# Reworked tail division and its range check for the last attention head, with an identity tile and a split first input load

A Trainium2 kernel in Tile, reviewed for correctness before it was run.

## The reference

~~~python
import numpy as np
import jax
import jax.numpy as jnp
def _softmax(x, axis=-1):
    return jax.nn.softmax(x, axis=axis)
def _gelu(x):
    return jax.nn.gelu(x, approximate=True)
def _silu(x):
    return jax.nn.silu(x)
def _sigmoid(x):
    return jax.nn.sigmoid(x)
def _layernorm(x, axis=-1, eps=1e-5):
    m = jnp.mean(x, axis=axis, keepdims=True)
    v = jnp.var(x, axis=axis, keepdims=True)
    return (x - m) / jnp.sqrt(v + eps)
def _scatter_add(tgt, idx, src, axis=0):
    return tgt.at[idx].add(src)
def _segment_sum(src, seg, n):
    return jax.ops.segment_sum(src, seg, n)
kernel_name = 'mk_conv_seq_d1_conv_nchw512_10f044'
def setup_inputs(seed: int = 0):
    np.random.seed(seed)
    _w = jnp.asarray
    def _rec_inputs():
        import jax
        import jax.numpy as jnp
        _gk = jax.random.key(seed)
        x = 7.22e-05 + 1 * jax.random.normal(jax.random.fold_in(_gk, 1), (16, 512, 32, 32), jnp.float32)
        return x
    x = _rec_inputs()
    def _L0_conv_setup():
        import jax, jax.numpy as jnp
        import numpy as np
        NUM_HEADS = 4
        NUM_GROUPS = 8
        EPS = 1e-05
        key = jax.random.key(seed)
        ks = jax.random.split(key, 4)
        b, c, h, w = (16, 512, 32, 32)
        x = jax.random.normal(ks[0], (b, c, h, w), dtype=jnp.float32)
        norm_gamma = jnp.ones((c,), dtype=jnp.float32)
        norm_beta = jnp.zeros((c,), dtype=jnp.float32)
        qkv_w = jax.random.normal(ks[1], (3 * c, c), dtype=jnp.float32) * c ** (-0.5)
        qkv_b = jnp.zeros((3 * c,), dtype=jnp.float32)
        proj_w = jax.random.normal(ks[2], (c, c), dtype=jnp.float32) * c ** (-0.5)
        proj_b = jnp.zeros((c,), dtype=jnp.float32)
        return {'x': x, 'norm_gamma': norm_gamma, 'norm_beta': norm_beta, 'qkv_w': qkv_w, 'qkv_b': qkv_b, 'proj_w': proj_w, 'proj_b': proj_b}
    _L0_conv_all = _L0_conv_setup()
    _L0_conv_in = {k: v for k, v in _L0_conv_all.items() if k in ('norm_gamma', 'norm_beta', 'qkv_w', 'qkv_b', 'proj_w', 'proj_b', )}
    del _L0_conv_all
    return {
        "x": x,
        "L0_conv_norm_gamma": _L0_conv_in["norm_gamma"],
        "L0_conv_norm_beta": _L0_conv_in["norm_beta"],
        "L0_conv_qkv_w": _L0_conv_in["qkv_w"],
        "L0_conv_qkv_b": _L0_conv_in["qkv_b"],
        "L0_conv_proj_w": _L0_conv_in["proj_w"],
        "L0_conv_proj_b": _L0_conv_in["proj_b"],
    }
def reference(x, L0_conv_norm_gamma, L0_conv_norm_beta, L0_conv_qkv_w, L0_conv_qkv_b, L0_conv_proj_w, L0_conv_proj_b):
    import jax
    import jax.numpy as jnp
    def _L0_conv_ref(x, norm_gamma, norm_beta, qkv_w, qkv_b, proj_w, proj_b):
        import jax, jax.numpy as jnp
        import numpy as np
        NUM_HEADS = 4
        NUM_GROUPS = 8
        EPS = 1e-05
        b, c, h, w = x.shape
        nh = NUM_HEADS
        dh = c // nh
        n = h * w
        xg = x.reshape(b, NUM_GROUPS, -1)
        mu = jnp.mean(xg, axis=-1, keepdims=True)
        var = jnp.var(xg, axis=-1, keepdims=True)
        xn = ((xg - mu) * jax.lax.rsqrt(var + EPS)).reshape(b, c, h, w)
        xn = xn * norm_gamma[:, None, None] + norm_beta[:, None, None]
        qkv = jnp.einsum('oc,bchw->bohw', qkv_w, xn) + qkv_b[:, None, None]
        q, k, v = jnp.split(qkv, 3, axis=1)
        def to_heads(t):
            return t.reshape(b, nh, dh, n).transpose(0, 1, 3, 2)
        q, k, v = (to_heads(q), to_heads(k), to_heads(v))
        scale = dh ** (-0.5)
        attn = jax.nn.softmax(jnp.einsum('bhnd,bhmd->bhnm', q, k) * scale, axis=-1)
        out = jnp.einsum('bhnm,bhmd->bhnd', attn, v)
        out = out.transpose(0, 1, 3, 2).reshape(b, c, h, w)
        out = jnp.einsum('oc,bchw->bohw', proj_w, out) + proj_b[:, None, None]
        return x + out
    def _gn(v, G=32, eps=1e-5):
        B_, C_, H_, W_ = v.shape
        g = v.reshape(B_, G, C_ // G, H_, W_)
        m = jnp.mean(g, axis=(2, 3, 4), keepdims=True)
        s = jnp.var(g, axis=(2, 3, 4), keepdims=True)
        return ((g - m) / jnp.sqrt(s + eps)).reshape(v.shape)
    def _ln_c(v, eps=1e-6):
        m = jnp.mean(v, axis=1, keepdims=True)
        s = jnp.var(v, axis=1, keepdims=True)
        return (v - m) / jnp.sqrt(s + eps)
    def _ln_t(v, eps=1e-5):
        m = jnp.mean(v, axis=-1, keepdims=True)
        s = jnp.var(v, axis=-1, keepdims=True)
        return (v - m) / jnp.sqrt(s + eps)
    def _to_tokens(v):
        B_, C_, H_, W_ = v.shape
        return v.reshape(B_, C_, H_ * W_).transpose(0, 2, 1)
    def _from_tokens(t, like):
        B_, C_, H_, W_ = like.shape
        return t.transpose(0, 2, 1).reshape(B_, C_, H_, W_)
    x = _L0_conv_ref(x, L0_conv_norm_gamma, L0_conv_norm_beta, L0_conv_qkv_w, L0_conv_qkv_b, L0_conv_proj_w, L0_conv_proj_b)
    return x
~~~

## The kernel before

This version passed the check below.

~~~python
import math
from contextlib import ExitStack
import concourse.bass as bass
import concourse.tile as tile
from concourse import mybir
from concourse.bass import ds, ts
from concourse.masks import make_identity
from concourse._compat import with_exitstack
F32 = mybir.dt.float32
I32 = mybir.dt.int32
AF = mybir.ActivationFunctionType
ALU = mybir.AluOpType
AX = mybir.AxisListType
P = 128
HEADS = 4
GROUPS = 8
EPS = 1e-5
BLK = 32
HALF = 512
LIMIT = 1e20
class Norm:
    def __init__(self, nc, gn, ps, avg, neghalf, gamma, beta, ncc, n, tag="acc"):
        self.tag = tag
        self.nc, self.gn, self.ps, self.avg, self.neghalf = nc, gn, ps, avg, neghalf
        self.gamma, self.beta, self.ncc, self.n = gamma, beta, ncc, n
    def chunk(self, mv, x, c):
        nc = self.nc
        st = self.gn.tile([P, self.n // HALF, 6], F32, tag="st", name="st")
        for h in range(self.n // HALF):
            nc.vector.bn_stats(st[:, h, :], x[:, ts(h, HALF)])
        nc.vector.bn_aggr(mv[:, c, :], st.rearrange("p h s -> p (h s)"))
    def group(self, mv):
        nc, gn, k = self.nc, self.gn, self.ncc
        mean = gn.tile([P, k], F32, tag="mean", name="mean")
        nc.vector.tensor_copy(mean, mv[:, :, 0])
        pm = self.ps.tile([P, HALF], F32, tag=self.tag, name="pm")
        nc.tensor.matmul(pm[:, :k], self.avg, mean, start=True, stop=True)
        d = gn.tile([P, k], F32, tag="d", name="d")
        nc.vector.tensor_sub(d, mean, pm[:, :k])
        d2 = gn.tile([P, k], F32, tag="d2", name="d2")
        nc.vector.tensor_mul(d2, d, d)
        v = gn.tile([P, k], F32, tag="vv", name="vv")
        nc.vector.tensor_add(v, d2, mv[:, :, 1])
        mu = gn.tile([P, k], F32, tag="mu", name="mu")
        nc.vector.tensor_copy(mu, pm[:, :k])
        pv = self.ps.tile([P, HALF], F32, tag=self.tag, name="pv")
        nc.tensor.matmul(pv[:, :k], self.avg, v, start=True, stop=True)
        ve = gn.tile([P, k], F32, tag="ve", name="ve")
        self.last = nc.vector.tensor_scalar_add(ve, pv[:, :k], EPS)
        rstd = gn.tile([P, k], F32, tag="rstd", name="rstd")
        nc.gpsimd.tensor_tensor(rstd, ve, self.neghalf, ALU.pow)
        sc = gn.tile([P, k], F32, tag="sc", name="sc")
        nc.vector.tensor_mul(sc, rstd, self.gamma)
        return mu, sc
    def shift(self, mu, sc):
        nc = self.nc
        t = self.gn.tile([P, self.ncc], F32, tag="t", name="t")
        nc.vector.tensor_mul(t, mu, sc)
        sh = self.gn.tile([P, self.ncc], F32, tag="sh", name="sh")
        nc.vector.tensor_sub(sh, self.beta, t)
        return sh
    def apply(self, xn, x, sc, sh, c, on_scalar):
        i = slice(c, c + 1)
        if on_scalar:
            self.nc.scalar.activation(xn, x, AF.Identity, bias=sh[:, i], scale=sc[:, i])
        else:
            self.nc.vector.tensor_scalar(xn, x, sc[:, i], sh[:, i], ALU.mult, ALU.add)
@with_exitstack
def attention_block(
    ctx: ExitStack,
    tc: tile.TileContext,
    x: bass.AP,
    gamma: bass.AP,
    beta: bass.AP,
    qkv_wT: bass.AP,
    qk_b: bass.AP,
    v_b: bass.AP,
    proj_wT: bass.AP,
    proj_b: bass.AP,
    out: bass.AP,
):
    nc = tc.nc
    B, C, N = x.shape
    NCC = C // P
    NH2 = N // HALF
    NB = N // P
    GC = C // GROUPS
    SCALE = 1.0 / math.sqrt(C // HEADS)
    assert C // HEADS == P and P % GC == 0 and GC % 32 == 0 and NCC == 4 and NH2 == 2
    dims = (B, C, N, NCC, NH2, NB, GC, SCALE)
    const = ctx.enter_context(tc.tile_pool(name="const", bufs=1))
    avg = const.tile([P, P], F32, name="avg")
    neghalf = const.tile([P, NCC], F32, name="neghalf")
    gamma_sb = const.tile([P, NCC], F32, name="gamma_sb")
    beta_sb = const.tile([P, NCC], F32, name="beta_sb")
    qkb_sb = const.tile([P, 2 * NCC], F32, name="qkb_sb")
    vb_sb = const.tile([P, NCC], F32, name="vb_sb")
    projb_sb = const.tile([P, NCC], F32, name="projb_sb")
    flag = const.tile([1, 1], I32, name="flag")
    consts = (avg, neghalf, gamma_sb, beta_sb, qkb_sb, vb_sb, projb_sb)
    sources = (gamma, beta, qkv_wT, qk_b, v_b, proj_wT, proj_b)
    with ExitStack() as fast:
        fast_path(fast, tc, x, sources, out, consts, flag, dims)
    redo = nc.values_load(flag[0:1, 0:1], min_val=0, max_val=1,
                          skip_runtime_bounds_check_because="a comparison's result: 0 or 1")
    with tc.If(redo > 0):
        with ExitStack() as general:
            general_path(general, tc, x, sources, out, consts, dims)
FACTORS = {
    1: ("a11", "b11"), 2: ("a12", "b21"), 3: ("s4", "b22"), 4: ("a22", "t4"),
    5: ("s1", "t1"), 6: ("s2", "t2"), 7: ("s3", "t3"),
}
SLOTS = {"a11": 0, "a12": 1, "a21": 2, "s3": 2, "a22": 3, "s1": 4, "s2": 5, "s4": 6}
KC = 2
Q = 256
OUTER = ((1, 5), (2, 6), (7, 4), (3,))
ORDER = (1, 2, 6, 5, 7, 4, 3)
def fast_path(ctx, tc, x, sources, out, consts, flag, dims):
    nc = tc.nc
    B, C, N, NCC, NH2, NB, GC, SCALE = dims
    gamma, beta, qkv_wT, qk_b, v_b, proj_wT, proj_b = sources
    avg, neghalf, gamma_sb, beta_sb, qkb_sb, vb_sb, projb_sb = consts
    HC = C // 2
    PAIRS = HEADS // 2
    DRAM, PSUM = bass.MemoryType.DRAM, bass.MemoryType.PSUM
    one = ctx.enter_context(tc.tile_pool(name="one", bufs=1))
    wpool = ctx.enter_context(tc.tile_pool(name="w", bufs=2))
    xpool = ctx.enter_context(tc.tile_pool(name="x", bufs=NCC))
    tpool = ctx.enter_context(tc.tile_pool(name="t", bufs=1))
    rpool = ctx.enter_context(tc.tile_pool(name="r", bufs=1))
    qkpool = ctx.enter_context(tc.tile_pool(name="qk", bufs=4))
    vpool = ctx.enter_context(tc.tile_pool(name="v", bufs=3))
    opool = ctx.enter_context(tc.tile_pool(name="o", bufs=HEADS + 1))
    ppool = ctx.enter_context(tc.tile_pool(name="p", bufs=3))
    lpool = ctx.enter_context(tc.tile_pool(name="l", bufs=1))
    upool = ctx.enter_context(tc.tile_pool(name="u", bufs=2))
    ypool = ctx.enter_context(tc.tile_pool(name="y", bufs=4))
    gn = ctx.enter_context(tc.tile_pool(name="gn", bufs=2))
    dpool = ctx.enter_context(tc.tile_pool(name="rows", bufs=4, space=DRAM))
    kept = ctx.enter_context(tc.tile_pool(name="kept", bufs=1, space=DRAM))
    ps_s = ctx.enter_context(tc.tile_pool(name="ps_s", bufs=2, space=PSUM))
    ps_o = ctx.enter_context(tc.tile_pool(name="ps_o", bufs=1, space=PSUM))
    ps_a = ctx.enter_context(tc.tile_pool(name="ps_a", bufs=2, space=PSUM))
    spans = one.tile([BLK, B * HEADS], F32, name="spans")
    ones = one.tile([BLK, 1], F32, name="ones")
    ones_sq = one.tile([P, P], F32, name="ones_sq")
    xs, xb, vs, qs, ks, os_, ob = {}, {}, {}, {}, {}, {}, {}
    mvs, scaled = {}, {}
    def load_x(b):
        for c in range(NCC):
            xs[b, c] = xpool.tile([P, N], F32, tag="x", name=f"x_{b}_{c}")
            for half in range(NH2 if b == 0 else 1):
                i = ts(half, HALF) if b == 0 else ds(0, N)
                nc.sync.dma_start(xs[b, c][:, i], x[b, ts(c, P), i])
    load_x(0)
    primer = one.tile([BLK, 1], F32, name="primer")
    nc.vector.memset(ones, 1.0)
    nc.scalar.activation(primer, ones, AF.Exp)
    nc.vector.memset(avg, 0.0)
    for g in range(P // GC):
        nc.vector.memset(avg[ts(g, GC), ts(g, GC)], 1.0 / GC)
    nc.vector.memset(neghalf, -0.5)
    nc.vector.memset(ones_sq, 1.0)
    for t, src in (
        (gamma_sb, gamma), (beta_sb, beta), (qkb_sb, qk_b), (vb_sb, v_b), (projb_sb, proj_b)
    ):
        nc.scalar.dma_start(t, src)
    norm = Norm(nc, gn, ps_a, avg, neghalf, gamma_sb, beta_sb, NCC, N, "y")
    def stats_chunk(b, c):
        if c == 0:
            mvs[b] = gn.tile([P, NCC, 2], F32, tag="mv", name=f"mv_{b}")
        norm.chunk(mvs[b], xs[b, c], c)
    def stats_group(b):
        mu, sc = norm.group(mvs.pop(b))
        scaled[b] = sc, norm.shift(mu, sc)
    def normalise(b, c, half):
        t = xs[b, c][:, ts(half, HALF)]
        sc, sh = scaled[b]
        norm.apply(t, t, sc, sh, c, b > 0 or c % 2 == 1)
    def halves(tiles, prefix):
        b = {
            f"b{r + 1}{h + 1}": [tiles[2 * r + k][:, ts(h, HALF)] for k in range(KC)]
            for r in range(2) for h in range(2)
        }
        b["t1"] = b["b12"]
        for n in ("t2", "t3", "t4"):
            b[n] = [
                tpool.tile([P, HALF], F32, tag=f"{prefix}{n}{k}", name=f"{prefix}{n}{k}")
                for k in range(KC)
            ]
        return b
    def sums_of_b(b, rows=(1, 2), chunks=range(KC)):
        def sub(o, i, j):
            for k in chunks:
                nc.vector.tensor_sub(b[o][k], b[i][k], b[j][k])
        if 1 in rows:
            sub("t1", "b12", "b11")
        if 2 in rows:
            sub("t2", "b22", "t1")
            sub("t3", "t2", "b11")
            sub("t4", "b21", "t2")
    def x_sums(b):
        xb[b] = halves([xs[b, c] for c in range(NCC)], "x")
        sums_of_b(xb[b])
    def o_blocks(b):
        ob[b] = halves([os_[b, h] for h in range(HEADS)], "o")
    def raw_blocks(site):
        if site == "proj":
            first, second = proj_wT[:, 0:HC], proj_wT[:, HC:C]
        else:
            first = qkv_wT[:, site * Q : (site + 1) * Q]
            second = qkv_wT[:, C + site * Q : C + (site + 1) * Q]
        return {
            "a11": first[: C // 2, :], "a12": first[C // 2 :, :],
            "a21": second[: C // 2, :], "a22": second[C // 2 :, :],
        }
    def load_block(dst, src):
        to = dst.rearrange("p (r k) d -> p r k d", k=KC)
        for k in range(KC):
            nc.sync.dma_start(
                to[:, :, k, :], src[ts(k, P), :].rearrange("p (r d) -> p r d", d=P)
            )
    stage, store = {}, {}
    for site in (*range(PAIRS), "proj"):
        for g, group in enumerate(OUTER):
            store[site, g] = kept.tile(
                [P, len(group), 7, P], F32, name=f"kept_{site}_{g}"
            )
    store["v"] = kept.tile([P, 7, KC, HC], F32, name="kept_v")
    store["last"] = kept.tile([P, 8, HALF], F32, name="kept_last")
    def stage_blocks(site):
        raw = raw_blocks(site)
        st = stage[site] = {}
        names = ("a11", "a12", "a21", "a22", "s1", "s2")
        if site == "proj":
            for n in names[:4]:
                st[n] = ypool.tile([P, HALF], F32, tag="y", name=f"st_{n}")
            for i, n in enumerate(names[4:]):
                st[n] = tpool.tile([P, HALF], F32, tag=f"ot2{i}", name=f"st_{n}")
        else:
            for i in range(3):
                t = opool.tile([P, N], F32, tag="o", name=f"st_{site}_{i}")
                for h in range(2):
                    st[names[2 * i + h]] = t[:, ts(h, HALF)]
        for n in names[:4]:
            load_block(st[n].rearrange("p (s d) -> p s d", d=P), raw[n])
    def stage_sums(site):
        st = stage[site]
        nc.vector.tensor_add(st["s1"], st["a21"], st["a22"])
        nc.vector.tensor_sub(st["s2"], st["s1"], st["a11"])
    def group_weights(site, g, first):
        group = OUTER[g]
        w = wpool.tile([P, 2, 7, P], F32, tag="w", name=f"w_{site}_{g}")
        if not first:
            nc.sync.dma_start(w[:, : len(group)], store[site, g])
            return w
        st, raw = stage[site], raw_blocks(site)
        for i, p in enumerate(group):
            n = FACTORS[p][0]
            flat = w[:, i, 0:4, :].rearrange("p s d -> p (s d)")
            if n in raw:
                load_block(w[:, i, 0:4, :], raw[n])
            elif n == "s1":
                nc.vector.tensor_add(flat, st["a21"], st["a22"])
            elif n == "s2":
                nc.vector.tensor_sub(flat, st["s1"], st["a11"])
            elif n == "s3":
                nc.vector.tensor_sub(flat, st["a11"], st["a21"])
            else:
                nc.vector.tensor_sub(flat, st["a12"], st["s2"])
            if site == "proj":
                nc.sync.dma_start(store["last"][:, p], flat)
        def at(n):
            return w[:, : len(group), SLOTS[n], :]
        nc.vector.tensor_add(at("s1"), at("a21"), at("a22"))
        nc.vector.tensor_sub(at("s3"), at("a11"), at("a21"))
        nc.vector.tensor_sub(at("s2"), at("s1"), at("a11"))
        nc.vector.tensor_sub(at("s4"), at("a12"), at("s2"))
        nc.sync.dma_start(store[site, g], w[:, : len(group)])
        return w
    wv = {}
    def stage_v():
        for i, n in enumerate(("a11", "a12", "a21", "a22", "s1", "s2", "s4")):
            if i < 4:
                t = ypool.tile([P, HALF], F32, tag="y", name=f"wv_{n}")
            else:
                t = tpool.tile([P, HALF], F32, tag=f"ot{2 + i % 2}{i // 6}", name=f"wv_{n}")
            wv[n] = t.rearrange("p (k m) -> p k m", m=HC)
        wv["s3"] = wv["a21"]
        base = 2 * C
        for n in ("a11", "a12", "a21", "a22"):
            r, kk = int(n[1]) - 1, int(n[2]) - 1
            for k in range(KC):
                nc.sync.dma_start(
                    wv[n][:, k, :], qkv_wT[ts(KC * kk + k, P), ds(base + r * HC, HC)]
                )
    def v_sums():
        nc.vector.tensor_sub(wv["s2"], wv["s1"], wv["a11"])
        nc.vector.tensor_sub(wv["s3"], wv["a11"], wv["a21"])
        nc.vector.tensor_sub(wv["s4"], wv["a12"], wv["s2"])
        for i, p in enumerate(ORDER):
            nc.sync.dma_start(store["v"][:, i], wv[FACTORS[p][0]])
    def strassen(name, mm, out_, width=HALF):
        t = {}
        def bank(which):
            return ps_a.tile([P, HALF], F32, tag=which, name=f"{name}_{which}")
        def kept_copy(n):
            t[n] = upool.tile(
                [P, HALF], F32, tag=n, bufs=1 if n == "u3" else 2, name=f"{name}_{n}"
            )
            nc.scalar.copy(t[n][:, :width], t["x"][:, :width])
        def p1():
            t["x"] = bank("x")
            mm(t["x"], 1, True)
            kept_copy("p1")
        def p2():
            t["y"] = bank("y")
            mm(t["y"], 2, True)
            out_("c11", t["y"], t["p1"])
        def p6():
            mm(t["x"], 6, False)
            kept_copy("u2")
        def p5():
            t["y"] = bank("y")
            mm(t["y"], 5, True)
        def p7():
            mm(t["x"], 7, False)
            kept_copy("u3")
            out_("c22", t["y"], t["u3"])
        def p4():
            mm(t["x"], 4, False)
            out_("c21", t["x"])
        def p3():
            mm(t["y"], 3, False)
            out_("c12", t["y"], t["u2"])
        units = {1: p1, 2: p2, 3: p3, 4: p4, 5: p5, 6: p6, 7: p7}
        return [units[i] for i in ORDER]
    def two_levels(name, site, b, blocks, finish):
        R = {}
        def part(g, i, row=None):
            t = R[g][:, i]
            return t if row is None else t[:, row, :]
        def group_units(g):
            group = OUTER[g]
            n = len(group)
            have = {}
            def weights():
                R[g] = rpool.tile([P, 2, 2, HALF], F32, tag=f"r{g % 3}", name=f"{name}_r{g}")
                have["w"] = group_weights(site, g, b == 0 and site != "proj")
            def inner_sum(m):
                have[m] = tpool.tile([P, 2, Q], F32, tag=f"in_{m}", name=f"{name}_{g}_{m}")
                a, c = {
                    "t1": ("b12", "b11"), "t2": ("b22", "t1"), "t3": ("t2", "b11"),
                    "t4": ("b21", "t2"),
                }[m]
                for i in range(n):
                    nc.vector.tensor_sub(have[m][:, i, :], inner(i, a), inner(i, c))
            def inner(i, m):
                if m[0] == "t":
                    return have[m][:, i, :]
                outer = blocks()[FACTORS[group[i]][1]]
                return outer[int(m[1]) - 1][:, ts(int(m[2]) - 1, Q)]
            def mm(acc, j, first):
                an, bn = FACTORS[j]
                for i in range(n):
                    nc.tensor.matmul(
                        acc[:, ts(i, Q)], have["w"][:, i, SLOTS[an], :], inner(i, bn),
                        start=(first and i == 0), stop=True, skip_group_check=True,
                    )
            def out_(which, a, c=None):
                row, half = int(which[1]) - 1, int(which[2]) - 1
                dst = R[g][:, :n, row, ts(half, Q)]
                def view(t):
                    return t[:, : n * Q].rearrange("p (i q) -> p i q", q=Q)
                if c is None:
                    nc.scalar.copy(dst, view(a))
                else:
                    nc.vector.tensor_add(dst, view(a), view(c))
            p1, p2, p6, p5, p7, p4, p3 = strassen(f"{name}_{g}", mm, out_, n * Q)
            return [
                lambda: (weights(), inner_sum("t1"), inner_sum("t2"), p1()),
                lambda: (inner_sum("t3"), p2()), lambda: (inner_sum("t4"), p6()),
                p5, p7, p4, lambda: (p3(), combine(g)),
            ]
        def combine(g):
            if g == 1:
                finish("c11", part(0, 0), part(1, 0))
                nc.vector.tensor_add(part(1, 1), part(0, 0), part(1, 1))
                nc.vector.tensor_add(part(1, 0), part(1, 1), part(0, 1))
            elif g == 2:
                nc.vector.tensor_add(part(2, 0), part(1, 1), part(2, 0))
                finish("c21", part(2, 0), part(2, 1))
                finish("c22", part(2, 0), part(0, 1))
            elif g == 3:
                finish("c12", part(1, 0), part(3, 0))
        return [group_units(g) for g in range(len(OUTER))]
    def qk_groups(b, pair):
        def finish(which, a, c):
            of, half = int(which[1]) - 1, int(which[2]) - 1
            st = (qs, ks)[of]
            for r in range(2):
                h = 2 * pair + r
                if (b, h) not in st:
                    st[b, h] = qkpool.tile([P, N], F32, tag=f"qk{of}", name=f"qk{of}_{b}_{h}")
                i = of * HEADS + h
                nc.vector.scalar_tensor_tensor(
                    st[b, h][:, ts(half, HALF)], a[:, r, :], qkb_sb[:, i : i + 1], c[:, r, :],
                    ALU.add, ALU.add,
                )
        return two_levels(f"qk_{b}_{pair}", pair, b, lambda: xb[b], finish)
    def v_units(b, jj):
        w = {}
        def weights(i):
            if b == 0:
                return wv[FACTORS[i][0]]
            at = ORDER.index(i)
            if at % 3 == 0:
                n = min(3, 7 - at)
                t = wpool.tile([P, 2 * 7 * P], F32, tag="w", name=f"w_v_{b}_{jj}_{at}")
                t = t[:, : n * KC * HC].rearrange("p (i k m) -> p i k m", k=KC, m=HC)
                nc.sync.dma_start(t, store["v"][:, at : at + n])
                for j in range(n):
                    w[ORDER[at + j]] = t[:, j]
            return w[i]
        def mm(acc, i, first):
            wi, bn = weights(i), FACTORS[i][1]
            for g in range(2):
                for k in range(KC):
                    nc.tensor.matmul(
                        acc[:, ts(g, HC)], xb[b][bn][k][:, ts(2 * jj + g, P)], wi[:, k, :],
                        start=(first and g == 0 and k == 0), stop=(k == KC - 1),
                        skip_group_check=True,
                    )
        def out_(which, a, c=None):
            pair, half = int(which[1]) - 1, int(which[2]) - 1
            if (b, pair) not in vs:
                vs[b, pair] = vpool.tile([P, 2, NB, P], F32, tag="v", name=f"v_{b}_{pair}")
            j = half * (NB // 2) + 2 * jj
            dst = vs[b, pair][:, :, j : j + 2, :].rearrange("p h j d -> p j h d")
            def view(t):
                return t.rearrange("p (j h d) -> p j h d", j=2, h=2)
            if c is None:
                nc.scalar.copy(dst, view(a))
            else:
                nc.vector.tensor_add(dst, view(a), view(c))
        return strassen(f"v_{b}_{jj}", mm, out_)
    def proj_groups(b):
        def finish(which, a, c):
            of, half = int(which[1]) - 1, int(which[2]) - 1
            for r in range(2):
                o = 2 * of + r
                t = ypool.tile([P, HALF], F32, tag="y", name=f"y_{b}_{o}_{half}")
                dma = nc.sync.dma_start(t, x[b, ts(o, P), ts(half, HALF)])
                tc.add_manual_dep(
                    dma.ins, last_eviction[b].ins.name,
                    mybir.DependencyInfo(
                        mybir.DependencyClass.Sync, mybir.DependencyReason.DATA
                    ),
                    reason="residual",
                )
                nc.vector.scalar_tensor_tensor(
                    t, a[:, r, :], projb_sb[:, o : o + 1], t, ALU.add, ALU.add
                )
                nc.vector.tensor_add(t, t, c[:, r, :])
                nc.sync.dma_start(out[b, ts(o, P), ts(half, HALF)], t)
        return two_levels(f"pp_{b}", "proj", b, lambda: ob[b], finish)
    ps, tot, po, rinv, last_eviction = {}, {}, {}, {}, {}
    steps = B * HEADS * NB
    def where(s):
        bh, j = divmod(s, NB)
        return (*divmod(bh, HEADS), j)
    def scores(s, half):
        b, h, j = where(s)
        sc = ps_s.tile([P, HALF], F32, tag="s", name=f"s_{s}_{half}")
        nc.tensor.matmul(
            sc, ks[b, h][:, ts(j, P)], qs[b, h][:, ts(half, HALF)], start=True, stop=True
        )
        if half == 0:
            ps[s] = ppool.tile([P, N], F32, tag="p", name=f"p_{s}")
        nc.scalar.activation(ps[s][:, ts(half, HALF)], sc, AF.Exp, scale=SCALE)
        i = ts(half, HALF) if s == steps - 1 else ds(0, N)
        if j == 0 or (half == 0 and s < steps - 1):
            return
        if j == 1:
            tot[b, h] = lpool.tile([P, N], F32, tag="tot", name=f"tot_{b}_{h}")
            nc.vector.tensor_add(tot[b, h], ps[s - 1], ps[s])
        else:
            nc.vector.tensor_add(tot[b, h][:, i], tot[b, h][:, i], ps[s][:, i])
    def denominators(b, h):
        t = tot.pop((b, h))
        tt = lpool.tile([P, N // BLK, BLK], F32, tag="tt", name=f"tt_{b}_{h}")
        nc.vector.transpose(tt.rearrange("p c m -> p (c m)"), t)
        part = lpool.tile([P, N // BLK], F32, tag="part", name=f"part_{b}_{h}")
        nc.vector.tensor_reduce(part, tt, AX.X, ALU.add)
        l = lpool.tile([BLK, 4, BLK], F32, tag="l", name=f"l_{b}_{h}")
        nc.vector.tensor_add(l[:, 0, :], part[ts(0, BLK), :], part[ts(1, BLK), :])
        nc.vector.tensor_add(l[:, 1, :], part[ts(2, BLK), :], part[ts(3, BLK), :])
        nc.vector.tensor_add(l[:, 2, :], l[:, 0, :], l[:, 1, :])
        nc.vector.transpose(l[:, 3, :], l[:, 2, :])
        r = lpool.tile([BLK, BLK], F32, tag="r", bufs=2, name=f"r_{b}_{h}")
        nc.vector.reciprocal(r, l[:, 3, :])
        row = dpool.tile([1, N], F32, tag="row", name=f"row_{b}_{h}")
        nc.sync.dma_start(row.rearrange("o (c i) -> (o c) i", i=BLK), r)
        rinv[b, h] = lpool.tile([P, N], F32, tag="rinv", name=f"rinv_{b}_{h}")
        nc.sync.dma_start(rinv[b, h], row.to_broadcast((P, N)))
        worst = lpool.tile([BLK, BLK], F32, tag="worst", name=f"worst_{b}_{h}")
        i = b * HEADS + h
        nc.vector.scalar_tensor_tensor(
            worst, l[:, 3, :], 1.0, r, ALU.mult, ALU.max, accum_out=spans[:, i : i + 1]
        )
    def last_division(b, h):
        t = tot.pop((b, h))
        for half in range(NH2):
            l = ps_s.tile([P, HALF], F32, tag="s", name=f"l_{half}")
            nc.tensor.matmul(l, ones_sq, t[:, ts(half, HALF)], start=True, stop=True)
            i = ts(half, HALF)
            r = lpool.tile([P, N], F32, tag="rinv", name=f"rinv_{b}_{h}") if half == 0 else r
            nc.vector.reciprocal(r[:, i], l)
            nc.vector.tensor_mul(os_[b, h][:, i], os_[b, h][:, i], r[:, i])
        return r
    def last_span(r):
        l = lpool.tile([P, N // BLK, BLK], F32, tag="tt", name="l_last")
        l = l.rearrange("p c m -> p (c m)")[:BLK, :]
        nc.vector.reciprocal(l, r[:BLK, :])
        nc.vector.scalar_tensor_tensor(
            l, l, 1.0, r[:BLK, :], ALU.mult, ALU.max,
            accum_out=spans[:, B * HEADS - 1 : B * HEADS],
        )
    def weighted_sum(s, half):
        b, h, j = where(s)
        if j == 0 and half == 0:
            po[b, h] = ps_o.tile([P, N], F32, tag="o", name=f"po_{b}_{h}")
        i = ts(half, HALF)
        nc.tensor.matmul(
            po[b, h][:, i], vs[b, h // 2][:, h % 2, j, :], ps[s][:, i],
            start=(j == 0), stop=(j == NB - 1),
        )
        if j == NB - 1:
            if (b, h) not in os_:
                os_[b, h] = opool.tile([P, N], F32, tag="o", name=f"o_{b}_{h}")
            last_eviction[b] = nc.scalar.copy(os_[b, h][:, i], po[b, h][:, i])
    def divide(b, h):
        nc.vector.tensor_mul(os_[b, h], os_[b, h], rinv.pop((b, h)))
    def spread(plan, units, first, last):
        for i, u in enumerate(units):
            plan[first + i * (last - first) // len(units)].append(u)
    def bias_of_v(o):
        acc = ps_a.tile([P, HALF], F32, tag="y", name=f"pb_{o}")
        half, r = divmod(o, 2)
        for c in range(NCC):
            block = stage["proj"][f"a{half + 1}{c // KC + 1}"]
            nc.tensor.matmul(
                acc[:, 0:1], block[:, ts(r * KC + c % KC, P)], vb_sb[:, c : c + 1],
                start=(c == 0), stop=(c == NCC - 1),
            )
        nc.vector.tensor_add(
            projb_sb[:, o : o + 1], projb_sb[:, o : o + 1], acc[:, 0:1]
        )
    def kept_projection():
        stage_sums("proj")
        for g in range(len(OUTER)):
            group_weights("proj", g, True)
    def staggered(lists):
        starts = (0, 4, 8, 14)[: len(lists)] if len(lists) != 3 else (0, 4, 10)
        at = [(a + i, g, u) for g, (a, us) in enumerate(zip(starts, lists))
              for i, u in enumerate(us)]
        return [u for _, _, u in sorted(at, key=lambda t: t[:2])]
    late = {}
    def last_loads(what):
        if what == "x":
            late["y"] = []
            for c in range(NCC):
                t = xpool.tile([P, N], F32, tag="x", name=f"y_{c}")
                nc.sync.dma_start(t, x[B - 1, ts(c, P), :])
                late["y"].append(t)
            return
        late["w"] = []
        for g in range(4):
            t = qkpool.tile([P, N], F32, tag=f"qk{g % 2}", name=f"wl_{g}")
            t = t.rearrange("p (i m) -> p i m", m=HALF)
            first = 2 * g
            n = slice(1, 2) if g == 0 else slice(0, 2)
            nc.sync.dma_start(t[:, n], store["last"][:, first + n.start : first + 2])
            late["w"] += [t[:, 0], t[:, 1]]
    def last_bias():
        for c in range(NCC):
            nc.scalar.activation(
                late["y"][c], late["y"][c], AF.Identity, bias=projb_sb[:, c : c + 1]
            )
    fine = []
    def last_projection(b):
        y, bl = late["y"], ob[b]
        x_, y_, z_, kept_ = {}, {}, {}, {}
        def mm(acc, r, p, first):
            for k in range(KC):
                nc.tensor.matmul(
                    acc, late["w"][p][:, ds((r * KC + k) * P, P)], bl[FACTORS[p][1]][k],
                    start=(first and k == 0), stop=(k == KC - 1), skip_group_check=True,
                )
        def add(row, r, half, a, done):
            o = 2 * row + r
            t = y[o][:, ts(half, HALF)]
            nc.vector.tensor_add(t, t, a)
            if done:
                (nc.sync, nc.scalar)[r].dma_start(out[b, ts(o, P), ts(half, HALF)], t)
        def copy(r, n):
            t = upool.tile([P, HALF], F32, tag=n, bufs=1 if n == "u3" else 2, name=f"l_{n}_{r}")
            nc.scalar.copy(t, x_[r])
            kept_[n, r] = t
        for r in range(2):
            x_[r] = ps_a.tile([P, HALF], F32, tag="x", name=f"lx_{r}")
            mm(x_[r], r, 1, True)
            copy(r, "p1")
        recip = last_division(b, HEADS - 1)
        sums_of_b(bl, (2,), (1,))
        for r in range(2):
            y_[r] = ps_a.tile([P, HALF], F32, tag="y", name=f"ly_{r}")
            mm(y_[r], r, 5, True)
            add(0, r, 0, kept_["p1", r], False)
        for r in range(2):
            z_[r] = ps_s.tile([P, HALF], F32, tag="s", name=f"lz_{r}")
            mm(z_[r], r, 2, True)
            add(0, r, 0, z_[r], True)
        for r in range(2):
            mm(x_[r], r, 6, False)
            copy(r, "u2")
        last_span(recip)
        for r in range(2):
            add(0, r, 1, kept_["u2", r], False)
        total = gn.tile([BLK, 1], F32, tag="total", name="total")
        nc.vector.tensor_reduce(total, spans, AX.X, ALU.add)
        for r in range(2):
            mm(x_[r], r, 7, False)
            copy(r, "u3")
            add(1, r, 1, kept_["u3", r], False)
            add(1, r, 1, y_[r], True)
        most = ps_s.tile([P, HALF], F32, tag="s", name="most")
        nc.tensor.matmul(most[:1, :1], total, ones, start=True, stop=True)
        ok = gn.tile([1, 1], F32, tag="fine", name="fine")
        nc.vector.tensor_scalar(ok, most[:1, :1], LIMIT, None, ALU.is_le)
        fine.append(ok)
        for r in range(2):
            mm(x_[r], r, 4, False)
            add(1, r, 0, x_[r], True)
        for r in range(2):
            mm(y_[r], r, 3, False)
            add(0, r, 1, y_[r], True)
    def plan_head(b, h):
        plan = [[] for _ in range(NB)]
        if h == 0:
            spread(plan, staggered(qk_groups(b, 1)), 0, NB)
            if b > 0:
                plan[3].append(lambda: o_blocks(b - 1))
                plan[3].append(lambda: sums_of_b(ob[b - 1]))
        elif h == 1:
            if b == 0:
                plan[0].append(lambda: stage_blocks("proj"))
                spread(plan, [lambda o=o: bias_of_v(o) for o in range(NCC)], 2, 6)
                plan[6].append(kept_projection)
            else:
                spread(plan, staggered(proj_groups(b - 1)), 0, NB)
            if b + 1 == B:
                plan[0].append(lambda: last_loads("x"))
            else:
                plan[0].append(lambda: load_x(b + 1))
                spread(plan, [lambda c=c: stats_chunk(b + 1, c) for c in range(NCC)], 2, 6)
                plan[5].append(lambda: stats_group(b + 1))
                plan[6] += [
                    lambda c=c, half=half: normalise(b + 1, c, half)
                    for half in range(NH2) for c in range(NCC)
                ]
        elif b + 1 == B:
            if h == 2:
                plan[0].append(lambda: last_loads("w"))
                plan[2].append(last_bias)
            else:
                os_[b, h] = opool.tile([P, N], F32, tag="o", name=f"o_{b}_{h}")
                plan[3].append(lambda: o_blocks(b))
                plan[3].append(lambda: sums_of_b(ob[b], (1,)))
                plan[4].append(lambda: sums_of_b(ob[b], (2,), (0,)))
        elif b + 1 < B:
            if h == 2:
                plan[0].append(lambda: x_sums(b + 1))
                spread(plan, staggered([v_units(b + 1, jj) for jj in range(2)]), 1, NB)
            else:
                spread(plan, staggered(qk_groups(b + 1, 0)), 0, NB)
        return plan
    def warm(n, name):
        acc = ps_s.tile([P, HALF], F32, tag="s", name=name)
        for _ in range(n):
            ins = nc.tensor.matmul(acc[:, :P], avg, avg, start=True, stop=True)
            tc.keep_in_program_order(ins)
    def run(units):
        for u in units:
            u()
    stage_v()
    stage_blocks(0)
    for c in range(NCC):
        stats_chunk(0, c)
    stats_group(0)
    before_power = norm.last
    warm(7, "warm")
    for half in range(NH2):
        for c in range(NCC):
            normalise(0, c, half)
    with tc.issue_after(before_power.ins):
        nc.vector.tensor_add(wv["s1"], wv["a21"], wv["a22"])
    v_sums()
    x_sums(0)
    run(staggered([v_units(0, 0), v_units(0, 1)]))
    stage_sums(0)
    run(staggered(qk_groups(0, 0)))
    stage_blocks(1)
    stage_sums(1)
    plan = []
    for s in range(steps + 1):
        units = []
        if s < steps:
            b, h, j = where(s)
            if j == 0:
                plan = plan_head(b, h)
            units = plan[j]
        if 0 < s < steps and s % NB == 0:
            denominators(*where(s - 1)[:2])
        for half in range(NH2):
            if s < steps:
                scores(s, half)
                if half == 0 and j == 2 and s > NB:
                    divide(*where(s - NB)[:2])
            if s > 0:
                weighted_sum(s - 1, half)
            n = (len(units) + 1) // 2
            run(units[half * n : (half + 1) * n])
        if s > 0:
            del ps[s - 1]
    last_projection(B - 1)
    nc.vector.tensor_scalar(flag, fine[0], -1.0, 1.0, ALU.mult, ALU.add)
def general_path(ctx, tc, x, sources, out, consts, dims):
    nc = tc.nc
    B, C, N, NCC, NH2, NB, GC, SCALE = dims
    qkv_wT, proj_wT = sources[2], sources[5]
    avg, neghalf, gamma_sb, beta_sb, qkb_sb, vb_sb, projb_sb = consts
    pool = ctx.enter_context(tc.tile_pool(name="g_one", bufs=1))
    work = ctx.enter_context(tc.tile_pool(name="g_two", bufs=2))
    ps_s = ctx.enter_context(tc.tile_pool(name="g_ps_s", bufs=2, space=bass.MemoryType.PSUM))
    ps_t = ctx.enter_context(tc.tile_pool(name="g_ps_t", bufs=2, space=bass.MemoryType.PSUM))
    ps_a = ctx.enter_context(tc.tile_pool(name="g_ps_a", bufs=2, space=bass.MemoryType.PSUM))
    ident = pool.tile([P, P], F32, name="ident")
    make_identity(nc, ident)
    wqkv = [pool.tile([P, 3 * C], F32, name=f"gw_{c}") for c in range(NCC)]
    wproj = [pool.tile([P, C], F32, name=f"gwp_{c}") for c in range(NCC)]
    for c in range(NCC):
        nc.sync.dma_start(wqkv[c], qkv_wT[ts(c, P), :])
        nc.sync.dma_start(wproj[c], proj_wT[ts(c, P), :])
    norm = Norm(nc, work, ps_a, avg, neghalf, gamma_sb, beta_sb, NCC, N)
    def product(lhs, rhs):
        acc = ps_a.tile([P, HALF], F32, tag="acc", name="g_acc")
        for c in range(NCC):
            nc.tensor.matmul(acc, lhs(c), rhs(c), start=(c == 0), stop=(c == NCC - 1))
        return acc
    with tc.For_i(0, B, 1) as b:
        xs = [pool.tile([P, N], F32, name=f"gx_{c}") for c in range(NCC)]
        xn = [pool.tile([P, N], F32, name=f"gxn_{c}") for c in range(NCC)]
        vs = [pool.tile([P, C], F32, name=f"gv_{j}") for j in range(NB)]
        q = [pool.tile([P, N], F32, name=f"gq_{w}") for w in range(2)]
        o = [pool.tile([P, N], F32, name=f"go_{h}") for h in range(HEADS)]
        mv = work.tile([P, NCC, 2], F32, tag="mv", name="g_mv")
        for c in range(NCC):
            nc.sync.dma_start(xs[c], x[ds(b, 1), ts(c, P), :].rearrange("b p n -> (b p) n"))
            norm.chunk(mv, xs[c], c)
        mu, sc = norm.group(mv)
        sh = norm.shift(mu, sc)
        for c in range(NCC):
            norm.apply(xn[c], xs[c], sc, sh, c, False)
        for j in range(NB):
            acc = product(lambda c: xn[c][:, ts(j, P)], lambda c: wqkv[c][:, 2 * C : 3 * C])
            nc.scalar.copy(vs[j], acc)
        for h in range(HEADS):
            for w in range(2):
                i = w * HEADS + h
                for half in range(NH2):
                    acc = product(
                        lambda c: wqkv[c][:, ts(i, P)], lambda c: xn[c][:, ts(half, HALF)]
                    )
                    nc.scalar.activation(
                        q[w][:, ts(half, HALF)], acc, AF.Identity, bias=qkb_sb[:, i : i + 1]
                    )
            for qb in range(NB):
                s = ps_s.tile([P, N], F32, tag="s", name="g_s")
                for half in range(NH2):
                    nc.tensor.matmul(
                        s[:, ts(half, HALF)], q[0][:, ts(qb, P)], q[1][:, ts(half, HALF)],
                        start=True, stop=True,
                    )
                nmax = work.tile([P, 1], F32, tag="nmax", name="g_nmax")
                nc.vector.tensor_reduce(nmax, s, AX.X, ALU.max, negate=True)
                nc.vector.tensor_scalar_mul(nmax, nmax, SCALE)
                p = work.tile([P, N], F32, tag="p", name="g_p")
                l = work.tile([P, 1], F32, tag="l", name="g_l")
                nc.scalar.activation(p, s, AF.Exp, bias=nmax, scale=SCALE, accum_out=l)
                rinv = work.tile([P, 1], F32, tag="rinv", name="g_rinv")
                nc.vector.reciprocal(rinv, l)
                nc.vector.tensor_scalar_mul(p, p, rinv)
                pT = work.tile([P, NB, P], F32, tag="pT", name="g_pT")
                for g in range(NB // 4):
                    t = ps_t.tile([P, 4, P], F32, tag="t", name="g_t")
                    for i in range(4):
                        nc.tensor.transpose(t[:, i, :], p[:, ts(4 * g + i, P)], ident)
                    nc.vector.tensor_copy(pT[:, 4 * g : 4 * g + 4, :], t)
                acc = ps_a.tile([P, HALF], F32, tag="acc", name="g_po")
                for j in range(NB):
                    nc.tensor.matmul(
                        acc[:, :P], vs[j][:, ts(h, P)], pT[:, j, :],
                        start=(j == 0), stop=(j == NB - 1),
                    )
                nc.scalar.copy(o[h][:, ts(qb, P)], acc[:, :P])
        for i in range(NCC):
            for half in range(NH2):
                acc = product(lambda c: wproj[c][:, ts(i, P)], lambda c: o[c][:, ts(half, HALF)])
                y = work.tile([P, HALF], F32, tag="y", name="g_y")
                nc.vector.scalar_tensor_tensor(
                    y, acc, projb_sb[:, i : i + 1], xs[i][:, ts(half, HALF)], ALU.add, ALU.add
                )
                nc.sync.dma_start(
                    out[ds(b, 1), ts(i, P), ts(half, HALF)].rearrange("b p n -> (b p) n"), y
                )
def kernel(**inputs):
    import numpy as np
    import concourse.bacc as bacc
    from concourse.bass_utils import run_bass_kernel_spmd
    def a(name):
        return np.asarray(inputs[name])
    def columns(v):
        return np.ascontiguousarray(v.reshape(-1, 128).T)
    x = a("x")
    b, c, h, w = x.shape
    qkv_b = a("L0_conv_qkv_b")
    arrays = {
        "x": np.ascontiguousarray(x.reshape(b, c, h * w)),
        "gamma": columns(a("L0_conv_norm_gamma")),
        "beta": columns(a("L0_conv_norm_beta")),
        "qkv_wT": np.ascontiguousarray(a("L0_conv_qkv_w").T),
        "qk_b": columns(qkv_b[: 2 * c]),
        "v_b": columns(qkv_b[2 * c :]),
        "proj_wT": np.ascontiguousarray(a("L0_conv_proj_w").T),
        "proj_b": columns(a("L0_conv_proj_b")),
    }
    nc = bacc.Bacc("TRN2", target_bir_lowering=False, num_devices=1)
    args = [
        nc.dram_tensor(f"in_{n}", v.shape, mybir.dt.from_np(v.dtype), kind="ExternalInput").ap()
        for n, v in arrays.items()
    ]
    args.append(nc.dram_tensor("out_y", (b, c, h * w), F32, kind="ExternalOutput").ap())
    with tile.TileContext(nc) as tc:
        attention_block(tc, *args)
    r = run_bass_kernel_spmd(nc, [{f"in_{n}": v for n, v in arrays.items()}], core_ids=[0])
    return r.results[0]["out_y"].reshape(b, c, h, w)
~~~

## The change

The last head's softmax denominators are now summed as eight one-column matmuls. The reciprocal therefore runs on a [128, 8] tile instead of on two [128, 512] PSUM banks. The reciprocals are spread along the diagonals of an identity matrix and broadcast to all partitions by a matmul with ones, and that result scales the head's output straight from PSUM. The range check for this head is computed from the same small columns and joins the other heads' total in a two-matmul accumulation. At the start, the second halves of the first batch's input are issued from the Scalar queue so that issue time is shared.

~~~diff
--- before.py
+++ after.py
@@ -140,19 +140,21 @@
     kept = ctx.enter_context(tc.tile_pool(name="kept", bufs=1, space=DRAM))
     ps_s = ctx.enter_context(tc.tile_pool(name="ps_s", bufs=2, space=PSUM))
     ps_o = ctx.enter_context(tc.tile_pool(name="ps_o", bufs=1, space=PSUM))
     ps_a = ctx.enter_context(tc.tile_pool(name="ps_a", bufs=2, space=PSUM))
-    spans = one.tile([BLK, B * HEADS], F32, name="spans")
+    spans = one.tile([BLK, B * HEADS - 1], F32, name="spans")
     ones = one.tile([BLK, 1], F32, name="ones")
     ones_sq = one.tile([P, P], F32, name="ones_sq")
+    ident = one.tile([P, P], F32, name="ident")
     xs, xb, vs, qs, ks, os_, ob = {}, {}, {}, {}, {}, {}, {}
     mvs, scaled = {}, {}
     def load_x(b):
         for c in range(NCC):
             xs[b, c] = xpool.tile([P, N], F32, tag="x", name=f"x_{b}_{c}")
             for half in range(NH2 if b == 0 else 1):
                 i = ts(half, HALF) if b == 0 else ds(0, N)
-                nc.sync.dma_start(xs[b, c][:, i], x[b, ts(c, P), i])
+                eng = nc.scalar if b == 0 and half == 1 else nc.sync
+                eng.dma_start(xs[b, c][:, i], x[b, ts(c, P), i])
     load_x(0)
     primer = one.tile([BLK, 1], F32, name="primer")
     nc.vector.memset(ones, 1.0)
     nc.scalar.activation(primer, ones, AF.Exp)
@@ -164,8 +166,9 @@
     for t, src in (
         (gamma_sb, gamma), (beta_sb, beta), (qkb_sb, qk_b), (vb_sb, v_b), (projb_sb, proj_b)
     ):
         nc.scalar.dma_start(t, src)
+    make_identity(nc, ident)
     norm = Norm(nc, gn, ps_a, avg, neghalf, gamma_sb, beta_sb, NCC, N, "y")
     def stats_chunk(b, c):
         if c == 0:
             mvs[b] = gn.tile([P, NCC, 2], F32, tag="mv", name=f"mv_{b}")
@@ -509,24 +512,41 @@
             worst, l[:, 3, :], 1.0, r, ALU.mult, ALU.max, accum_out=spans[:, i : i + 1]
         )
     def last_division(b, h):
         t = tot.pop((b, h))
+        acc = ps_s.tile([P, HALF], F32, tag="s", name="l_last")
+        for j in range(NB):
+            nc.tensor.matmul(
+                acc[:, j : j + 1], t[:, ts(j, P)], ones_sq[:, 0:1], start=(j == 0), stop=True,
+                skip_group_check=True,
+            )
+        r = lpool.tile([P, NB], F32, tag="part", name="r_last")
+        nc.vector.reciprocal(r, acc[:, :NB])
+        l = lpool.tile([P, NB], F32, tag="l", name="l_col")
+        nc.scalar.copy(l, acc[:, :NB])
+        blocks = lpool.tile([P, NB, P], F32, tag="tt", name="r_blocks")
+        n = NB // NH2
         for half in range(NH2):
-            l = ps_s.tile([P, HALF], F32, tag="s", name=f"l_{half}")
-            nc.tensor.matmul(l, ones_sq, t[:, ts(half, HALF)], start=True, stop=True)
+            i = ts(half, n)
+            nc.vector.tensor_mul(
+                blocks[:, i, :], ident.unsqueeze(1).to_broadcast([P, n, P]),
+                r[:, i].unsqueeze(2).to_broadcast([P, n, P]),
+            )
+        for half in range(NH2):
+            rows = ps_s.tile([P, HALF], F32, tag="s", name=f"rows_{half}")
+            nc.tensor.matmul(
+                rows, ones_sq, blocks[:, ts(half, n), :].rearrange("p j q -> p (j q)"),
+                start=True, stop=True,
+            )
             i = ts(half, HALF)
-            r = lpool.tile([P, N], F32, tag="rinv", name=f"rinv_{b}_{h}") if half == 0 else r
-            nc.vector.reciprocal(r[:, i], l)
-            nc.vector.tensor_mul(os_[b, h][:, i], os_[b, h][:, i], r[:, i])
-        return r
-    def last_span(r):
-        l = lpool.tile([P, N // BLK, BLK], F32, tag="tt", name="l_last")
-        l = l.rearrange("p c m -> p (c m)")[:BLK, :]
-        nc.vector.reciprocal(l, r[:BLK, :])
-        nc.vector.scalar_tensor_tensor(
-            l, l, 1.0, r[:BLK, :], ALU.mult, ALU.max,
-            accum_out=spans[:, B * HEADS - 1 : B * HEADS],
-        )
+            nc.vector.tensor_mul(os_[b, h][:, i], os_[b, h][:, i], rows)
+        return l, r
+    def last_span(l, r):
+        worst = lpool.tile([P, NB], F32, tag="worst", name="worst_last")
+        span = gn.tile([P, 1], F32, tag="span", name="span_last")
+        nc.vector.tensor_max(worst, l, r)
+        nc.vector.tensor_reduce(span, worst, AX.X, ALU.add)
+        return span
     def weighted_sum(s, half):
         b, h, j = where(s)
         if j == 0 and half == 0:
             po[b, h] = ps_o.tile([P, N], F32, tag="o", name=f"po_{b}_{h}")
@@ -610,9 +630,9 @@
         for r in range(2):
             x_[r] = ps_a.tile([P, HALF], F32, tag="x", name=f"lx_{r}")
             mm(x_[r], r, 1, True)
             copy(r, "p1")
-        recip = last_division(b, HEADS - 1)
+        l, recip = last_division(b, HEADS - 1)
         sums_of_b(bl, (2,), (1,))
         for r in range(2):
             y_[r] = ps_a.tile([P, HALF], F32, tag="y", name=f"ly_{r}")
             mm(y_[r], r, 5, True)
@@ -623,20 +643,21 @@
             add(0, r, 0, z_[r], True)
         for r in range(2):
             mm(x_[r], r, 6, False)
             copy(r, "u2")
-        last_span(recip)
         for r in range(2):
             add(0, r, 1, kept_["u2", r], False)
+        span = last_span(l, recip)
         total = gn.tile([BLK, 1], F32, tag="total", name="total")
         nc.vector.tensor_reduce(total, spans, AX.X, ALU.add)
         for r in range(2):
             mm(x_[r], r, 7, False)
             copy(r, "u3")
             add(1, r, 1, kept_["u3", r], False)
             add(1, r, 1, y_[r], True)
         most = ps_s.tile([P, HALF], F32, tag="s", name="most")
-        nc.tensor.matmul(most[:1, :1], total, ones, start=True, stop=True)
+        nc.tensor.matmul(most[:1, :1], total, ones, start=True, stop=False)
+        nc.tensor.matmul(most[:1, :1], span, ones_sq[:, 0:1], start=False, stop=True)
         ok = gn.tile([1, 1], F32, tag="fine", name="fine")
         nc.vector.tensor_scalar(ok, most[:1, :1], LIMIT, None, ALU.is_le)
         fine.append(ok)
         for r in range(2):
~~~

## The check

The check is the build for the chip, then a run in the instruction-level simulator with its race detector on. The run must end, and the outputs must be finite and agree with the reference within bounds. The ways it can end:

A. it passes
B. a data race: two accesses to the same memory (SBUF, PSUM or DRAM) that nothing orders, a PSUM bank conflict among them
C. a semaphore race: a wait that different increments can meet, or an increment or clear that is not ordered with a wait and can change what the wait sees
D. deadlock or hang: instructions wait on each other for ever, whether the build finds the cycle, the simulator stops, or the run times out
E. NaN or inf turns up in an output or on the way
F. wrong values: finite, but they differ from the reference by more than the check allows
G. a read of memory that was never written or still holds another tile's data, or an access out of bounds
H. the build refuses the kernel: no space, an operand or instruction that the hardware rules do not allow, or a check of the builder such as low-precision accumulation
I. the chip stops the program with an error

## The review, before the run

**SBUF space (least trusted).** The fast path holds every pool open at once, together with `const`. Slots are padded to 32 bytes per partition, and each tag costs `bufs` times its largest tile. Bytes per partition after the change:
- `const`: 512 + 7·32 = 736
- `one`: spans 256 (252 padded), ones 32, ones_sq 512, ident 512, primer 32 = 1344
- `w`: 2·7168 = 14336
- `x`: 4·4096 = 16384
- `t`: 16 tags·2048 = 32768
- `r`: 3·8192 = 24576
- `qk`: 2·4·4096 = 32768
- `v`: 3·8192 = 24576
- `o`: 5·4096 = 20480
- `p`: 3·4096 = 12288
- `l`: tot, tt and rinv 12288, part 128, l 512, r 256, worst 128 = 13312
- `u`: 5·2048 = 10240
- `y`: 4·2048 = 8192
- `gn`: 2·(64 + 14·32) = 1024

The total is 213,024. The Trainium skill's SBUF page gives 224 KiB active less a 16 KiB descriptor scratch, which is 212,992 bytes. The sum is 32 bytes over, and anything else the builder reserves makes it worse.

The old version came to 212,448 and fitted with 544 bytes to spare. The change adds 512 for `ident = one.tile([P, P], F32, name="ident")` and 64 for the two slots of `tag="span"`. Cutting `spans` from 64 to 63 columns saves nothing after padding. The new `lpool` tiles reuse `part`, `l`, `tt` and `worst` without enlarging any of them. Without slot padding the sum would be about 212,336 and would fit, so the verdict rests on the padding rule.

**Column sums.** `acc[:, j : j + 1]` receives `t[:, ts(j, P)]` transposed times a column of ones, so acc[q, j] is the denominator of column 128·j + q. Only j = 0 has `start`. It clears the bank's written bits, so each later column finds its bit clear and overwrites. Same-bank accesses within one tile are kept in order. Safe.

**Two readers of one bank.** `nc.vector.reciprocal(r, acc[:, :NB])` and `nc.scalar.copy(l, acc[:, :NB])` have no data dependence on each other. The Trainium skill's PSUM page says two engines reading one bank and quadrant do collide. Tile orders any same-bank pair within a tensor, so a wait should separate them. A small doubt remains.

**Broadcast.** blocks[p, j, q] = ident[p, q]·r[p, j]. Multiplying by `ones_sq` gives rows[m, (j, q)] = r[q, j], which matches columns 512·half onward for j = 4·half to 4·half + 3. The shapes agree at [128, 4, 128], and the final multiply has one PSUM input. Denominators are finite and positive on normal data, so 0·r makes no NaN.

**PSUM slots.** `ps_s` uses 2 banks, `ps_o` 2 and `ps_a` 4, which is 8 as before. On tag `s` the order is l_last, rows_0, rows_1, lz_0, lz_1, most. rows_1 waits for the reciprocal and copy of acc. lz_0 waits for the multiply that reads rows_0. There is no cycle.

**Single-slot `lpool` tags.** The previous `part`, `l`, `tt` and `worst` tiles belong to head 62, whose readers all precede the tail. `l` and `r` stay live until `last_span`, and nothing later asks for those slots.

**Range check.** `denominators` runs for heads 0 to 62, so all 63 columns of `spans` are written before the reduction. The last head adds `span` over 128 partitions. The `most` pair uses start then accumulate on the same element, and only `[:1, :1]` is read. The sum is far below 1e20, so `flag` becomes 0.

**First load.** Sync and Scalar write disjoint column halves of each x tile, and both `bn_stats` reads depend on their own half. Safe.

**Identity.** `make_identity(nc, ident)` is already used this way in the general path. It writes all of `ident` long before the tail reads it. Tile orders that read.

**Semaphores.** All are generated by Tile; the change adds no manual ones.

Chances: A 0.30, B 0.05, C 0.01, D 0.03, E 0.01, F 0.03, G 0.02, H 0.54, I 0.01.

Forecast: H

## The result

The version was refused by the build.

~~~text
ValueError: Not enough space for pool "gn" with 1 kb per partition, max_allocated=0 in MemoryType.SB. There was 0.8125 kb per partition left
  Pool allocated at kernel.py:138
  line 876, in kernel: attention_block(tc, *args)
~~~

## The repair

A later version passed the same check. Against the failing version:

~~~diff
--- before.py
+++ after.py
@@ -144,7 +144,6 @@
     spans = one.tile([BLK, B * HEADS - 1], F32, name="spans")
     ones = one.tile([BLK, 1], F32, name="ones")
     ones_sq = one.tile([P, P], F32, name="ones_sq")
-    ident = one.tile([P, P], F32, name="ident")
     xs, xb, vs, qs, ks, os_, ob = {}, {}, {}, {}, {}, {}, {}
     mvs, scaled = {}, {}
     def load_x(b):
@@ -167,7 +166,6 @@
         (gamma_sb, gamma), (beta_sb, beta), (qkb_sb, qk_b), (vb_sb, v_b), (projb_sb, proj_b)
     ):
         nc.scalar.dma_start(t, src)
-    make_identity(nc, ident)
     norm = Norm(nc, gn, ps_a, avg, neghalf, gamma_sb, beta_sb, NCC, N, "y")
     def stats_chunk(b, c):
         if c == 0:
@@ -528,7 +526,7 @@
         for half in range(NH2):
             i = ts(half, n)
             nc.vector.tensor_mul(
-                blocks[:, i, :], ident.unsqueeze(1).to_broadcast([P, n, P]),
+                blocks[:, i, :], late["ident"].unsqueeze(1).to_broadcast([P, n, P]),
                 r[:, i].unsqueeze(2).to_broadcast([P, n, P]),
             )
         for half in range(NH2):
@@ -595,6 +593,8 @@
                 late["y"].append(t)
             return
         late["w"] = []
+        late["ident"] = ypool.tile([P, HALF], F32, tag="y", name="ident")[:, :P]
+        make_identity(nc, late["ident"])
         for g in range(4):
             t = qkpool.tile([P, N], F32, tag=f"qk{g % 2}", name=f"wl_{g}")
             t = t.rearrange("p (i m) -> p i m", m=HALF)
~~~

## Which parts matter

Each of these was run through the same check:

- only the part of the repair at lines 170 to 170 (from `make_identity(nc, ident)`) of the failing version: was refused by the build, as before
- only the part of the repair at lines 598 to 598 (from `for g in range(4):`) of the failing version: was refused by the build, as before
- the repair without its part at lines 147 to 147 (from `ident = one.tile([P, P], F32, name="ident")`) of the failing version: was refused by the build, as before

## Why

**Fault.** The line `ident = one.tile([P, P], F32, name="ident")` adds a fifth tile to pool `one`. That pool has one slot per tag and stays open for the whole fast path. The tile costs 128·4 = 512 bytes per partition, and the SBUF budget had less than that left.

**Arithmetic.** Bytes per partition, with each slot padded to 32, for the pools opened before `gn`:
- `const` 736, `one` 1344, `w` 14336, `x` 16384, `t` 32768, `r` 24576
- `qk` 32768, `v` 24576, `o` 20480, `p` 12288, `l` 13312, `u` 10240, `y` 8192

These sum to 212,000.

`gn` comes last among the SBUF pools. It has `bufs=2`, one 64-byte tag (`st`) and fourteen 32-byte tags, so 2·(64 + 14·32) = 1024. That is the "1 kb" of the message. Unpadded, the same tags would come to 2·252 = 504 bytes, so the message also confirms the padding.

The tool reports 0.8125 kb left, which is 832 bytes. The pool misses by 1024 − 832 = 192 bytes.

Without `ident`, 832 + 512 = 1344 bytes would have been left. By the same count the passing version needed 960 for `gn`, because it had no `tag="span"`, and so had 384 to spare. The change spends 512 on `ident` and 64 on the two slots of `span`, a total of 576. Narrowing `spans` to `B * HEADS - 1` columns goes from 256 to 252 bytes, which pads back to 256 and saves nothing.

`span` is not the deciding cost. Dropping it alone would leave `gn` at 960, still above 832 (not run). The passing repair keeps it: 1024 fits in 1344 with 320 to spare.

**Repair.** The line that removes the fault is the deletion of `ident = one.tile([P, P], F32, name="ident")`. The repair without that deletion was refused. In that run nothing writes or reads the `ident` of pool `one` any more, so declaring the tile is enough to take the space.

The identity still has to live somewhere. The repair borrows a slot with `late["ident"] = ypool.tile([P, HALF], F32, tag="y", name="ident")[:, :P]`. Tag `y` already has four 2048-byte slots, so the pool does not grow.

The slot is free for this use. `last_loads("w")` is planned for head 2 of the last batch. The final `proj_groups` units, which fill tag `y`, are planned for head 1. `last_projection` takes its `y` tiles from `xpool`, and no later code asks `ypool` for another tile.

The remaining lines move the producer and the reader: `make_identity(nc, late["ident"])`, the operand `late["ident"].unsqueeze(1)`, and the removal of the early `make_identity(nc, ident)`. They free no space. The removal alone was refused, and so was the addition in `last_loads` alone. They are needed only because the name `ident` no longer exists. This cures the fault, since the space asked for really shrinks by 512 bytes.

The column sums and the Scalar-queue input load take no new SBUF. The range check adds only the 64 bytes of `span`, and the diagonal broadcast matters to the refusal only through the identity it reads. They all stay in the repaired version, which passed.

**Not settled.** The figures imply about 212,832 usable bytes, 160 below 224 KiB less 16 KiB. Nothing shown says what takes those 160 bytes. Deleting the declaration with the other lines left as they were was not run; it would leave the name `ident` undefined.

## On a chip

No program was built, so nothing reached a chip. The limit is real all the same: the Trainium skill's SBUF page gives trn2 about 208 KiB per partition after the descriptor scratch, and by the count above the tiles need 213,024 bytes, 32 more than 208 KiB. What an unchecked overrun would do was not run.

## The review in hindsight

The forecast was right, and the cause was named. The deciding step was the full count of every open pool, followed by "The sum is 32 bytes over, and anything else the builder reserves makes it worse." It charged 512 bytes to `ident` and 64 to `span`, and it noted that the narrower `spans` saves nothing. Its 1024 bytes for `gn` is the tool's figure.

One real flaw is the limit. The review took "212,992 bytes" as exact, although the skill page says about 208 KiB. It therefore found a spare of "544 bytes" in the old version, where the message implies 384, and an overrun of 32 where the tool found 192. The second half of its sentence, about further reserves, covered that gap.

The proviso "the verdict rests on the padding rule" was fair at the time. The message settles it: `gn` is 1 kb only with 32-byte slots.

## What to carry to other kernels

When a change adds a tile to a pool with `bufs=1` in a kernel that already fills SBUF, sum every open pool with slots padded to 32 bytes, and multiply each tag by its `bufs`. Expect the usable space to be slightly under 224 KiB less 16 KiB. The pool named in the message is the one that no longer fits, which need not be the one that grew most. A tile needed only late can borrow a slot of an existing tag whose other users are done, and removing a tile's uses without its declaration gives no space back.
